# A change to a kernel

A Trainium2 kernel in Tile. Each change is traced through the code before it is run; then its result is given, and at the end why.

## The inputs

The reference program's inputs, by name, type and shape:

~~~text
x: float32 [8, 256, 256]
ctx_1024: float32 [8, 120, 256]
g_xattn: float32 [1]
g_ffn: float32 [1]
L0_xattn_w_q: float32 [256, 1024]
L0_xattn_w_kv: float32 [256, 2048]
L0_xattn_w_out: float32 [1024, 256]
L0_xattn_b_out: float32 [256]
L0_ffn_W1: float32 [8, 1024, 256]
L0_ffn_W2: float32 [8, 256, 1024]
L0_ffn_Wr: float32 [8, 256]
~~~

## The kernel

This version passes the check below.

~~~python
from contextlib import ExitStack
import concourse.bass as bass
import concourse.tile as tile
from concourse import mybir
from concourse.bass import ds, ts
from concourse.masks import make_identity
from concourse._compat import with_exitstack
F32 = mybir.dt.float32
AF = mybir.ActivationFunctionType
ALU = mybir.AluOpType
AX = mybir.AxisListType
P = 128
B, N, D = 8, 256, 256
M = 120
HEADS, DH = 16, 64
INNER = HEADS * DH
E, DFF = 8, 1024
T = B * N
NBLK = T // P
GB = 4
GT = GB * P
NG = NBLK // GB
DC = D // P
IC = INNER // P
FC = DFF // P
LN_EPS = 1e-5
QK_SCALE = DH**-0.5
@with_exitstack
def tile_gated_xattn_moe(
    ctx: ExitStack,
    tc: tile.TileContext,
    x: bass.AP,
    ctxT: bass.AP,
    g_xattn: bass.AP,
    g_ffn: bass.AP,
    w_q: bass.AP,
    w_kv: bass.AP,
    w_out: bass.AP,
    b_out: bass.AP,
    w1T: bass.AP,
    w2T: bass.AP,
    wrT: bass.AP,
    out: bass.AP,
):
    nc = tc.nc
    const = ctx.enter_context(tc.tile_pool(name="const", bufs=1))
    small = ctx.enter_context(tc.tile_pool(name="small", bufs=3))
    wexp = ctx.enter_context(tc.tile_pool(name="wexp", bufs=2))
    ps_big = ctx.enter_context(
        tc.tile_pool(name="ps_big", bufs=2, space=bass.MemoryType.PSUM)
    )
    ps_tr = ctx.enter_context(
        tc.tile_pool(name="ps_tr", bufs=2, space=bass.MemoryType.PSUM)
    )
    ps_mm = ctx.enter_context(
        tc.tile_pool(name="ps_mm", bufs=2, space=bass.MemoryType.PSUM)
    )
    ident = const.tile([P, P], F32, name="ident")
    make_identity(nc, ident)
    eps_t = const.tile([P, 1], F32, name="eps_t")
    nc.vector.memset(eps_t, LN_EPS)
    rank = const.tile([P, E], F32, name="rank")
    for e in range(E):
        nc.vector.memset(rank[:, e : e + 1], float(E - e))
    x_sb = const.tile([P, NBLK, D], F32, name="x_sb")
    x_v = x.rearrange("(n p) d -> p n d", p=P)
    xn2T = const.tile([P, DC, T], F32, name="xn2T")
    gate = const.tile([P, NBLK, E], F32, name="gate")
    wr_sb = const.tile([P, DC, E], F32, name="wr_sb")
    tg = const.tile([P, 2], F32, name="tg")
    bias_sb = const.tile([P, D], F32, name="bias_sb")
    def layer_norm_stats(blocks, tag):
        n = len(blocks)
        st = small.tile([P, n, nc.vector.BN_STATS_DIM], F32, tag="st", name=f"st_{tag}")
        mv = small.tile([P, n, nc.vector.BN_AGGR_DIM], F32, tag="mv", name=f"mv_{tag}", bufs=5)
        for i, blk in enumerate(blocks):
            nc.vector.bn_stats(st[:, i, :], x_sb[:, blk, :])
            nc.vector.bn_aggr(mv[:, i, :], st[:, i, :])
        sd = small.tile([P, n], F32, tag="sd", name=f"sd_{tag}")
        nc.scalar.activation(sd, mv[:, :, 1], AF.Sqrt, bias=eps_t)
        rstd = small.tile([P, n], F32, tag="rstd", name=f"rstd_{tag}", bufs=5)
        nc.vector.reciprocal(rstd, sd)
        return mv, rstd
    def layer_norm_T(dst, blocks, mv, rstd, pool, tag):
        trs = [
            ps_tr.tile([P, GB, P], F32, tag="tr", name=f"lnT_{tag}_{c}") for c in range(DC)
        ]
        for i, blk in enumerate(blocks):
            xn = pool.tile([P, D], F32, tag="xn", name=f"xn_{tag}_{i}")
            nc.vector.tensor_scalar(
                xn, x_sb[:, blk, :], mv[:, i, 0:1], rstd[:, i : i + 1],
                ALU.subtract, ALU.mult,
            )
            for c in range(DC):
                nc.tensor.transpose(trs[c][:, i, :], xn[:, ts(c, P)], ident)
        for c in range(DC):
            nc.vector.tensor_copy(dst[:, c, :], trs[c].rearrange("p n t -> p (n t)"))
    def router(g):
        pl = ps_mm.tile([P, 512], F32, tag="mm", name=f"pl_{g}")
        lg = pl[:, : GB * E].rearrange("p (n e) -> p n e", e=E)
        for i in range(GB):
            for c in range(DC):
                nc.tensor.matmul(
                    lg[:, i, :],
                    lhsT=xn2T[:, c, ts(g * GB + i, P)],
                    rhs=wr_sb[:, c, :],
                    start=(c == 0),
                    stop=(c == DC - 1),
                )
        def t3(tag):
            return small.tile([P, GB, E], F32, tag=tag, name=f"{tag}_{g}")
        def t2(tag):
            return small.tile([P, GB], F32, tag=tag, name=f"{tag}_{g}")
        def wide(t):
            return t.unsqueeze(2).to_broadcast([P, GB, E])
        rank3 = rank.unsqueeze(1).to_broadcast([P, GB, E])
        def pick(p, which):
            m = t2(f"m{which}")
            nc.vector.tensor_reduce(m, p, AX.X, ALU.max)
            sc = t3(f"sc{which}")
            nc.vector.tensor_tensor(sc, p, wide(m), ALU.is_equal)
            nc.vector.tensor_tensor(sc, sc, rank3, ALU.mult)
            s = t2(f"s{which}")
            nc.vector.tensor_reduce(s, sc, AX.X, ALU.max)
            oh = t3(f"oh{which}")
            nc.vector.tensor_tensor(oh, sc, wide(s), ALU.is_equal)
            return m, oh
        lmax = t2("lmax")
        nc.vector.tensor_reduce(lmax, lg, AX.X, ALU.max)
        p = t3("p")
        nc.vector.tensor_tensor(p, lg, wide(lmax), ALU.subtract)
        nc.scalar.activation(p, p, AF.Exp)
        m1, oh1 = pick(p, 1)
        p2 = t3("p2")
        nc.vector.tensor_scalar(p2, oh1, -2.0, None, ALU.mult)
        nc.vector.tensor_tensor(p2, p2, p, ALU.add)
        m2, oh2 = pick(p2, 2)
        den = t2("den")
        nc.vector.tensor_tensor(den, m1, m2, ALU.add)
        rden = t2("rden")
        nc.vector.reciprocal(rden, den)
        nc.vector.tensor_scalar(rden, rden, tg[:, 1:2], None, ALU.mult)
        nc.vector.tensor_tensor(oh1, oh1, oh2, ALU.add)
        nc.vector.tensor_tensor(oh1, oh1, p, ALU.mult)
        nc.vector.tensor_tensor(gate[:, ts(g, GB), :], oh1, wide(rden), ALU.mult)
    experts = {}
    def load_expert(e):
        w1 = wexp.tile([P, DC, DFF], F32, tag="w1", name=f"w1_{e}")
        nc.sync.dma_start(w1, w1T[e].rearrange("(c p) f -> p c f", p=P))
        w2 = wexp.tile([P, FC, D], F32, tag="w2", name=f"w2_{e}")
        nc.sync.dma_start(w2, w2T[e].rearrange("(c p) d -> p c d", p=P))
        experts[e] = (w1, w2)
    with tc.tile_pool(name="wattn", bufs=1) as wattn, tc.tile_pool(
        name="attn", bufs=2
    ) as ap:
        wq_sb = wattn.tile([P, DC, INNER], F32, name="wq_sb")
        wkv_sb = wattn.tile([P, DC, 2 * INNER], F32, name="wkv_sb")
        wo_sb = wattn.tile([P, IC, D], F32, name="wo_sb")
        ctxT_sb = wattn.tile([P, DC, B * M], F32, name="ctxT_sb")
        ctx_v = ctxT.rearrange("(c p) t -> p c t", p=P)
        wkv_v = w_kv.rearrange("(c p) f -> p c f", p=P)
        for g in range(NG):
            nc.sync.dma_start(x_sb[:, ts(g, GB), :], x_v[:, ts(g, GB), :])
        nc.scalar.dma_start(ctxT_sb, ctx_v)
        nc.scalar.dma_start(wkv_sb[:, :, :INNER], wkv_v[:, :, :INNER])
        nc.sync.dma_start(wq_sb, w_q.rearrange("(c p) f -> p c f", p=P))
        nc.scalar.dma_start(wkv_sb[:, :, INNER:], wkv_v[:, :, INNER:])
        for i, src in enumerate((g_xattn, g_ffn)):
            nc.gpsimd.dma_start(tg[:, i : i + 1], src.partition_broadcast(P))
        nc.gpsimd.dma_start(bias_sb, b_out.partition_broadcast(P))
        nc.sync.dma_start(wo_sb, w_out.rearrange("(c p) d -> p c d", p=P))
        nc.gpsimd.dma_start(wr_sb, wrT.rearrange("(c p) e -> p c e", p=P))
        load_expert(0)
        load_expert(1)
        ln1 = [
            layer_norm_stats(range(g * GB, (g + 1) * GB), f"a{g}") for g in range(NG)
        ]
        nc.scalar.activation(tg, tg, AF.Tanh)
        nc.vector.tensor_scalar(bias_sb, bias_sb, tg[:, 0:1], None, ALU.mult)
        MG = 2 * M
        def project(g):
            kT = ap.tile([P, IC, MG], F32, tag="kT", name=f"kT_{g}")
            for ci in range(0, IC, 2):
                pk = ps_mm.tile([P, 512], F32, tag="mm", name=f"pk_{g}_{ci}")
                for h in range(2):
                    for c in range(DC):
                        nc.tensor.matmul(
                            pk[:, ts(h, MG)],
                            lhsT=wkv_sb[:, c, ts(ci + h, P)],
                            rhs=ctxT_sb[:, c, ts(g, MG)],
                            start=(c == 0),
                            stop=(c == DC - 1),
                        )
                nc.vector.tensor_copy(
                    kT[:, ci : ci + 2, :].rearrange("p c m -> p (c m)"), pk[:, : 2 * MG]
                )
            vs = []
            for b in (2 * g, 2 * g + 1):
                v = ap.tile([M, INNER], F32, tag="v", name=f"v_{b}", bufs=3)
                for j in range(2):
                    pv = ps_mm.tile([P, 512], F32, tag="mm", name=f"pv_{b}_{j}")
                    for c in range(DC):
                        nc.tensor.matmul(
                            pv[:M, :],
                            lhsT=ctxT_sb[:, c, ts(b, M)],
                            rhs=wkv_sb[:, c, ds(INNER + j * 512, 512)],
                            start=(c == 0),
                            stop=(c == DC - 1),
                        )
                    nc.scalar.copy(v[:, ts(j, 512)], pv[:M, :])
                vs.append(v)
            xnT = ap.tile([P, DC, GT], F32, tag="xnT", name=f"xnT_{g}", bufs=1)
            layer_norm_T(xnT, range(g * GB, (g + 1) * GB), *ln1[g], ap, f"a{g}")
            nc.gpsimd.tensor_tensor(
                x_sb[:, ts(g, GB), :],
                x_sb[:, ts(g, GB), :],
                bias_sb.unsqueeze(1).to_broadcast([P, GB, D]),
                ALU.add,
            )
            qT = ap.tile([P, IC, GT], F32, tag="qT", name=f"qT_{g}", bufs=1)
            for ci in range(IC):
                pq = ps_mm.tile([P, 512], F32, tag="mm", name=f"pq_{g}_{ci}")
                for c in range(DC):
                    nc.tensor.matmul(
                        pq,
                        lhsT=wq_sb[:, c, ts(ci, P)],
                        rhs=xnT[:, c, :],
                        start=(c == 0),
                        stop=(c == DC - 1),
                    )
                nc.scalar.copy(qT[:, ci, :], pq)
            return qT, kT, vs
        def scores(u, qT, kT):
            b, o, nb = u
            bg = b % 2
            psc = ps_big.tile([P, 2, 512], F32, tag="big", name=f"psc_{b}_{o}_{nb}")
            for i in range(4):
                for j in range(2):
                    nc.tensor.matmul(
                        psc[:, j, ts(i, M)],
                        lhsT=qT[ts(j, DH), 4 * o + i, ds(bg * N + nb * P, P)],
                        rhs=kT[ts(j, DH), 4 * o + i, ts(bg, M)],
                        start=True,
                        stop=True,
                    )
            s4 = psc[:, :, : 4 * M].rearrange("p j (i m) -> p j i m", m=M)
            mx = small.tile([P, 8], F32, tag="mx", name=f"mx_{b}_{o}_{nb}")
            nc.vector.tensor_reduce(
                mx.rearrange("p (j i) -> p j i", i=4), s4, AX.X, ALU.max
            )
            pr = ap.tile([P, 8, M], F32, tag="pr", name=f"pr_{b}_{o}_{nb}", bufs=3)
            nc.vector.tensor_tensor(
                pr.rearrange("p (j i) m -> p j i m", i=4),
                s4,
                mx.rearrange("p (j i) -> p j i", i=4)
                .unsqueeze(3)
                .to_broadcast([P, 2, 4, M]),
                ALU.subtract,
            )
            nc.scalar.activation(pr, pr, AF.Exp, scale=QK_SCALE)
            sm = small.tile([P, 8], F32, tag="sm", name=f"sm_{b}_{o}_{nb}")
            nc.vector.tensor_reduce(sm, pr, AX.X, ALU.add)
            nc.vector.reciprocal(sm, sm)
            nc.gpsimd.tensor_tensor(
                pr, pr, sm.unsqueeze(2).to_broadcast([P, 8, M]), ALU.mult
            )
            return pr
        live = {}
        def finish(u, pr, v):
            b, o, nb = u
            if nb == 0:
                live["pT"] = ap.tile([M, 8, N], F32, tag="pT", name=f"pT_{b}_{o}")
            pT = live["pT"]
            for j in range(2):
                tr = ps_tr.tile([P, GB, P], F32, tag="tr", name=f"tr_{b}_{o}_{nb}_{j}")
                for i in range(4):
                    nc.tensor.transpose(tr[:M, i, :], pr[:, 4 * j + i, :], ident)
                nc.scalar.copy(pT[:, ts(j, 4), ts(nb, P)], tr[:M, :, :])
            if nb == 0:
                return
            if o == 0:
                live["oT"] = ap.tile([P, IC, N], F32, tag="oT", name=f"oT_{b}")
            oT = live["oT"]
            for h in range(2):
                po = ps_mm.tile([P, 2, N], F32, tag="mm", name=f"po_{b}_{o}_{h}")
                for k in range(2):
                    i = 2 * h + k
                    for j in range(2):
                        nc.tensor.matmul(
                            po[ts(j, DH), k, :],
                            lhsT=v[:, ts(2 * (4 * o + i) + j, DH)],
                            rhs=pT[:, 4 * j + i, :],
                            start=True,
                            stop=True,
                        )
                nc.vector.tensor_copy(oT[:, ds(4 * o + 2 * h, 2), :], po)
            if o == 0:
                return
            pw = ps_mm.tile([P, 2, D], F32, tag="mm", name=f"pw_{b}")
            for k in range(2):
                for ci in range(IC):
                    nc.tensor.matmul(
                        pw[:, k, :],
                        lhsT=oT[:, ci, ts(k, P)],
                        rhs=wo_sb[:, ci, :],
                        start=(ci == 0),
                        stop=(ci == IC - 1),
                    )
            nc.vector.scalar_tensor_tensor(
                x_sb[:, ts(b, 2), :], pw, tg[:, 0:1], x_sb[:, ts(b, 2), :],
                ALU.mult, ALU.add,
            )
            if b % 2 == 1:
                g = b // 2
                blocks = range(g * GB, (g + 1) * GB)
                st = layer_norm_stats(blocks, f"f{g}")
                layer_norm_T(xn2T[:, :, ts(g, GT)], blocks, *st, ap, f"f{g}")
                router(g)
        pending = None
        for g in range(NG):
            qT, kT, vs = project(g)
            for b in (2 * g, 2 * g + 1):
                for o in range(2):
                    for nb in range(2):
                        u = (b, o, nb)
                        pr = scores(u, qT, kT)
                        if pending is not None:
                            finish(*pending)
                        pending = (u, pr, vs[b % 2])
        finish(*pending)
    out_v = out.rearrange("(n p) d -> p n d", p=P)
    with tc.tile_pool(name="ffn", bufs=2) as fp:
        def up(e, g):
            w1 = experts[e][0]
            hT = fp.tile([P, FC, GT], F32, tag="hT", name=f"hT_{e}_{g}")
            for f in range(0, FC, 2):
                ph = ps_big.tile([P, 2, 512], F32, tag="big", name=f"ph_{e}_{g}_{f}")
                for k in range(2):
                    for c in range(DC):
                        nc.tensor.matmul(
                            ph[:, k, :],
                            lhsT=w1[:, c, ts(f + k, P)],
                            rhs=xn2T[:, c, ts(g, GT)],
                            start=(c == 0),
                            stop=(c == DC - 1),
                        )
                nc.scalar.activation(hT[:, f : f + 2, :], ph, AF.Silu)
            return hT
        def down(e, g, hT):
            w2 = experts[e][1]
            for half in range(2):
                pool, tag = ((ps_mm, "mm"), (ps_tr, "tr"))[half]
                py = pool.tile([P, 2, D], F32, tag=tag, name=f"py_{e}_{g}_{half}")
                for k in range(2):
                    i = 2 * half + k
                    for f in range(FC):
                        nc.tensor.matmul(
                            py[:, k, :],
                            lhsT=hT[:, f, ts(i, P)],
                            rhs=w2[:, f, :],
                            start=(f == 0),
                            stop=(f == FC - 1),
                        )
                for k in range(2):
                    blk = g * GB + 2 * half + k
                    nc.vector.scalar_tensor_tensor(
                        x_sb[:, blk, :], py[:, k, :], gate[:, blk, e : e + 1],
                        x_sb[:, blk, :], ALU.mult, ALU.add,
                    )
            if e == E - 1:
                nc.sync.dma_start(out_v[:, ts(g, GB), :], x_sb[:, ts(g, GB), :])
        pending = None
        for e in range(E):
            for g in range(NG):
                hT = up(e, g)
                if pending is not None:
                    down(*pending)
                    if g == 0 and e + 1 < E:
                        load_expert(e + 1)
                pending = (e, g, hT)
        down(*pending)
def kernel(**inputs):
    import numpy as _np
    import concourse.bacc as _bacc
    import concourse.tile as _tile
    from concourse import mybir as _mybir
    from concourse.bass_utils import run_bass_kernel_spmd as _run
    a = {name: _np.asarray(v) for name, v in inputs.items()}
    laid_out = {
        "x": a["x"].reshape(T, D),
        "ctxT": a["ctx_1024"].reshape(B * M, D).transpose(1, 0),
        "g_xattn": a["g_xattn"],
        "g_ffn": a["g_ffn"],
        "w_q": a["L0_xattn_w_q"],
        "w_kv": a["L0_xattn_w_kv"],
        "w_out": a["L0_xattn_w_out"],
        "b_out": a["L0_xattn_b_out"],
        "w1T": a["L0_ffn_W1"].transpose(0, 2, 1),
        "w2T": a["L0_ffn_W2"].transpose(0, 2, 1),
        "wrT": a["L0_ffn_Wr"].transpose(1, 0),
    }
    nc = _bacc.Bacc("TRN2", target_bir_lowering=False, num_devices=1)
    arrays, args = {}, []
    for name, v in laid_out.items():
        v = _np.ascontiguousarray(v)
        arrays[f"in_{name}_dram"] = v
        args.append(
            nc.dram_tensor(
                f"in_{name}_dram", v.shape, _mybir.dt.from_np(v.dtype), kind="ExternalInput"
            ).ap()
        )
    args.append(
        nc.dram_tensor(
            "out_0_dram", (T, D), _mybir.dt.from_np(_np.dtype("float32")), kind="ExternalOutput"
        ).ap()
    )
    with _tile.TileContext(nc) as tc:
        tile_gated_xattn_moe(tc, *args)
    r = _run(nc, [arrays], core_ids=[0])
    return r.results[0]["out_0_dram"].reshape(B, N, D)
~~~

## The check

Each version is built for the chip and then run in the instruction-level simulator with its race detector on. The run must end, and the outputs must be finite and agree with the reference within bounds. A version can fail by a data race, a semaphore race, a deadlock, NaN or inf, wrong values, a read of memory that it has not written, or a refusal by the build. The simulator fills memory that was never written with NaN and refuses most reads of bytes that still belong to an earlier tile. Tile gives a tile its slot at its first write; tiles of one tag take their slots in the order in which the code first writes them, while other ready work may be reordered; a deadlock over slots is found when the kernel is built.

## Change 1, to the kernel above

~~~diff
--- before.py
+++ after.py
@@ -6,6 +6,7 @@
 from concourse.masks import make_identity
 from concourse._compat import with_exitstack
 F32 = mybir.dt.float32
+I32 = mybir.dt.int32
 AF = mybir.ActivationFunctionType
 ALU = mybir.AluOpType
 AX = mybir.AxisListType
@@ -23,6 +24,12 @@
 DC = D // P
 IC = INNER // P
 FC = DFF // P
+XW = 272
+XID = D + E
+LASTS = E
+FULLS = 2 * NBLK - 1
+SURE = FULLS - (E - 1)
+NOWHERE = E * T
 LN_EPS = 1e-5
 QK_SCALE = DH**-0.5
 @with_exitstack
@@ -45,7 +52,6 @@
     nc = tc.nc
     const = ctx.enter_context(tc.tile_pool(name="const", bufs=1))
     small = ctx.enter_context(tc.tile_pool(name="small", bufs=3))
-    wexp = ctx.enter_context(tc.tile_pool(name="wexp", bufs=2))
     ps_big = ctx.enter_context(
         tc.tile_pool(name="ps_big", bufs=2, space=bass.MemoryType.PSUM)
     )
@@ -55,6 +61,8 @@
     ps_mm = ctx.enter_context(
         tc.tile_pool(name="ps_mm", bufs=2, space=bass.MemoryType.PSUM)
     )
+    routed = tc.dram_tile([E * T + P, XW], F32, name="routed")
+    acc = tc.dram_tile([T + P, D], F32, name="acc")
     ident = const.tile([P, P], F32, name="ident")
     make_identity(nc, ident)
     eps_t = const.tile([P, 1], F32, name="eps_t")
@@ -62,10 +70,24 @@
     rank = const.tile([P, E], F32, name="rank")
     for e in range(E):
         nc.vector.memset(rank[:, e : e + 1], float(E - e))
-    x_sb = const.tile([P, NBLK, D], F32, name="x_sb")
     x_v = x.rearrange("(n p) d -> p n d", p=P)
-    xn2T = const.tile([P, DC, T], F32, name="xn2T")
-    gate = const.tile([P, NBLK, E], F32, name="gate")
+    before = const.tile([P, P], F32, name="before")
+    nc.gpsimd.memset(before, 1.0)
+    nc.gpsimd.affine_select(
+        before, before, [[1, P]], ALU.is_gt, 0.0, base=0, channel_multiplier=-1
+    )
+    ones = const.tile([P, P], F32, name="ones")
+    nc.gpsimd.memset(ones, 1.0)
+    tally = const.tile([P, NBLK + 1, E], F32, name="tally")
+    nc.vector.memset(tally[:, 0, :], 0.0)
+    first_row = const.tile([P, E], F32, name="first_row")
+    for e in range(E):
+        nc.vector.memset(first_row[:, e : e + 1], float(e * T))
+    number = const.tile([P, NBLK], I32, name="number")
+    nc.gpsimd.iota(number, [[P, NBLK]], base=0, channel_multiplier=1)
+    empty = const.tile([P, XW], F32, name="empty")
+    nc.vector.memset(empty, 0.0)
+    nc.gpsimd.iota(empty[:, XID : XID + 1].bitcast(I32), [[0, 1]], base=T, channel_multiplier=1)
     wr_sb = const.tile([P, DC, E], F32, name="wr_sb")
     tg = const.tile([P, 2], F32, name="tg")
     bias_sb = const.tile([P, D], F32, name="bias_sb")
@@ -81,12 +103,15 @@
         rstd = small.tile([P, n], F32, tag="rstd", name=f"rstd_{tag}", bufs=5)
         nc.vector.reciprocal(rstd, sd)
         return mv, rstd
-    def layer_norm_T(dst, blocks, mv, rstd, pool, tag):
+    def layer_norm_T(dst, blocks, mv, rstd, pool, tag, rows=None):
         trs = [
             ps_tr.tile([P, GB, P], F32, tag="tr", name=f"lnT_{tag}_{c}") for c in range(DC)
         ]
         for i, blk in enumerate(blocks):
-            xn = pool.tile([P, D], F32, tag="xn", name=f"xn_{tag}_{i}")
+            if rows is None:
+                xn = pool.tile([P, D], F32, tag="xn", name=f"xn_{tag}_{i}")
+            else:
+                xn = rows[:, i, :D]
             nc.vector.tensor_scalar(
                 xn, x_sb[:, blk, :], mv[:, i, 0:1], rstd[:, i : i + 1],
                 ALU.subtract, ALU.mult,
@@ -95,14 +120,15 @@
                 nc.tensor.transpose(trs[c][:, i, :], xn[:, ts(c, P)], ident)
         for c in range(DC):
             nc.vector.tensor_copy(dst[:, c, :], trs[c].rearrange("p n t -> p (n t)"))
-    def router(g):
+    sends = []
+    def router(g, xn2T, rows):
         pl = ps_mm.tile([P, 512], F32, tag="mm", name=f"pl_{g}")
         lg = pl[:, : GB * E].rearrange("p (n e) -> p n e", e=E)
         for i in range(GB):
             for c in range(DC):
                 nc.tensor.matmul(
                     lg[:, i, :],
-                    lhsT=xn2T[:, c, ts(g * GB + i, P)],
+                    lhsT=xn2T[:, c, ts(i, P)],
                     rhs=wr_sb[:, c, :],
                     start=(c == 0),
                     stop=(c == DC - 1),
@@ -135,24 +161,66 @@
         nc.vector.tensor_scalar(p2, oh1, -2.0, None, ALU.mult)
         nc.vector.tensor_tensor(p2, p2, p, ALU.add)
         m2, oh2 = pick(p2, 2)
+        both = t3("both")
+        nc.vector.tensor_tensor(both, oh1, oh2, ALU.add)
+        for i in range(GB):
+            n = g * GB + i
+            nc.vector.tensor_tensor(
+                tally[:, n + 1, :], tally[:, n, :], both[:, i, :], ALU.add
+            )
+        pp = ps_mm.tile([P, 512], F32, tag="mm", name=f"pp_{g}")
+        nc.tensor.matmul(
+            pp[:, : GB * E],
+            lhsT=before,
+            rhs=both.rearrange("p n e -> p (n e)"),
+            start=True,
+            stop=False,
+        )
+        nc.tensor.matmul(
+            pp[:, : GB * E],
+            lhsT=ones,
+            rhs=tally[:, ts(g, GB), :].rearrange("p n e -> p (n e)"),
+            start=False,
+            stop=True,
+        )
         den = t2("den")
         nc.vector.tensor_tensor(den, m1, m2, ALU.add)
         rden = t2("rden")
         nc.vector.reciprocal(rden, den)
         nc.vector.tensor_scalar(rden, rden, tg[:, 1:2], None, ALU.mult)
-        nc.vector.tensor_tensor(oh1, oh1, oh2, ALU.add)
-        nc.vector.tensor_tensor(oh1, oh1, p, ALU.mult)
-        nc.vector.tensor_tensor(gate[:, ts(g, GB), :], oh1, wide(rden), ALU.mult)
-    experts = {}
-    def load_expert(e):
-        w1 = wexp.tile([P, DC, DFF], F32, tag="w1", name=f"w1_{e}")
-        nc.sync.dma_start(w1, w1T[e].rearrange("(c p) f -> p c f", p=P))
-        w2 = wexp.tile([P, FC, D], F32, tag="w2", name=f"w2_{e}")
-        nc.sync.dma_start(w2, w2T[e].rearrange("(c p) d -> p c d", p=P))
-        experts[e] = (w1, w2)
+        nc.vector.tensor_tensor(both, both, p, ALU.mult)
+        nc.vector.tensor_tensor(rows[:, :, D : D + E], both, wide(rden), ALU.mult)
+        nc.vector.tensor_copy(
+            rows[:, :, XID : XID + 1].bitcast(I32), number[:, ts(g, GB)].unsqueeze(2)
+        )
+        place = t3("place")
+        nc.vector.tensor_tensor(
+            place,
+            pp[:, : GB * E].rearrange("p (n e) -> p n e", e=E),
+            first_row.unsqueeze(1).to_broadcast([P, GB, E]),
+            ALU.add,
+        )
+        for which, oh in enumerate((oh1, oh2)):
+            nc.vector.tensor_tensor(oh, oh, place, ALU.mult)
+            slot = small.tile([P, GB], I32, tag=f"slot{which}", name=f"slot{which}_{g}")
+            with nc.allow_low_precision("row numbers under 2**24, exact"):
+                nc.vector.tensor_reduce(slot, oh, AX.X, ALU.add)
+            for i in range(GB):
+                send = nc.gpsimd.indirect_dma_start(
+                    out=routed[:, :],
+                    out_offset=bass.IndirectOffsetOnAxis(ap=slot[:, i : i + 1], axis=0),
+                    in_=rows[:, i, :],
+                    in_offset=None,
+                )
+                for other in sends:
+                    tc.declare_no_dep(
+                        send.ins, other.ins, reason="each row of a list is sent once"
+                    )
+                sends.append(send)
     with tc.tile_pool(name="wattn", bufs=1) as wattn, tc.tile_pool(
         name="attn", bufs=2
     ) as ap:
+        x_sb = wattn.tile([P, NBLK, D], F32, name="x_sb")
         wq_sb = wattn.tile([P, DC, INNER], F32, name="wq_sb")
         wkv_sb = wattn.tile([P, DC, 2 * INNER], F32, name="wkv_sb")
         wo_sb = wattn.tile([P, IC, D], F32, name="wo_sb")
@@ -170,8 +238,13 @@
         nc.gpsimd.dma_start(bias_sb, b_out.partition_broadcast(P))
         nc.sync.dma_start(wo_sb, w_out.rearrange("(c p) d -> p c d", p=P))
         nc.gpsimd.dma_start(wr_sb, wrT.rearrange("(c p) e -> p c e", p=P))
-        load_expert(0)
-        load_expert(1)
+        for e in range(E):
+            nc.scalar.dma_start(
+                routed[ts(e, T), :].rearrange("(n p) w -> p n w", p=P),
+                empty.unsqueeze(1).to_broadcast([P, NBLK, XW]),
+            )
+        nc.scalar.dma_start(routed[ds(NOWHERE, P), :], empty)
+        nc.scalar.dma_start(acc[ds(T, P), :], empty[:, :D])
         ln1 = [
             layer_norm_stats(range(g * GB, (g + 1) * GB), f"a{g}") for g in range(NG)
         ]
@@ -314,8 +387,14 @@
                 g = b // 2
                 blocks = range(g * GB, (g + 1) * GB)
                 st = layer_norm_stats(blocks, f"f{g}")
-                layer_norm_T(xn2T[:, :, ts(g, GT)], blocks, *st, ap, f"f{g}")
-                router(g)
+                nc.sync.dma_start(
+                    acc[ts(g, GT), :].rearrange("(n p) d -> p n d", p=P),
+                    x_sb[:, ts(g, GB), :],
+                )
+                xn2T = ap.tile([P, DC, GT], F32, tag="xn2T", name=f"xn2T_{g}", bufs=1)
+                rows = wattn.tile([P, GB, XW], F32, tag="rows", name=f"rows_{g}", bufs=2)
+                layer_norm_T(xn2T, blocks, *st, ap, f"f{g}", rows)
+                router(g, xn2T, rows)
         pending = None
         for g in range(NG):
             qT, kT, vs = project(g)
@@ -328,57 +407,176 @@
                             finish(*pending)
                         pending = (u, pr, vs[b % 2])
         finish(*pending)
-    out_v = out.rearrange("(n p) d -> p n d", p=P)
-    with tc.tile_pool(name="ffn", bufs=2) as fp:
-        def up(e, g):
-            w1 = experts[e][0]
-            hT = fp.tile([P, FC, GT], F32, tag="hT", name=f"hT_{e}_{g}")
-            for f in range(0, FC, 2):
-                ph = ps_big.tile([P, 2, 512], F32, tag="big", name=f"ph_{e}_{g}_{f}")
-                for k in range(2):
-                    for c in range(DC):
-                        nc.tensor.matmul(
-                            ph[:, k, :],
-                            lhsT=w1[:, c, ts(f + k, P)],
-                            rhs=xn2T[:, c, ts(g, GT)],
-                            start=(c == 0),
-                            stop=(c == DC - 1),
-                        )
-                nc.scalar.activation(hT[:, f : f + 2, :], ph, AF.Silu)
+    with tc.tile_pool(name="wexp", bufs=1) as wexp, tc.tile_pool(
+        name="ffn", bufs=2
+    ) as fp:
+        w1_sb = wexp.tile([P, E, DC, DFF], F32, name="w1_sb")
+        w2_sb = wexp.tile([P, E, FC, D], F32, name="w2_sb")
+        for e in range(E):
+            nc.sync.dma_start(w1_sb[:, e], w1T[e].rearrange("(c p) f -> p c f", p=P))
+            nc.sync.dma_start(w2_sb[:, e], w2T[e].rearrange("(c p) d -> p c d", p=P))
+        def row(tag, n, dtype=F32):
+            return small.tile([P, n], dtype, tag=tag, name=tag, bufs=1)
+        pc = ps_mm.tile([P, 512], F32, tag="mm", name="pc")
+        nc.tensor.matmul(
+            pc[:, :E], lhsT=ones, rhs=tally[:, NBLK, :], start=True, stop=True
+        )
+        tiles_i = row("tiles_i", E, I32)
+        nc.vector.tensor_scalar(tiles_i, pc[:, :E], float(P - 1), None, ALU.add)
+        nc.vector.tensor_scalar(tiles_i, tiles_i, 7, None, ALU.arith_shift_right)
+        full = row("full", E)
+        nc.vector.tensor_scalar(full, tiles_i, -1.0, 0.0, ALU.add, ALU.max)
+        last_row = row("last_row", E, I32)
+        nc.vector.scalar_tensor_tensor(
+            last_row, full, float(P), first_row, ALU.mult, ALU.add
+        )
+        upto = row("upto", E)
+        one8 = row("one8", E)
+        nc.vector.memset(one8, 1.0)
+        nc.vector.tensor_tensor_scan(upto, one8, full, 0.0, ALU.mult, ALU.add)
+        at = row("at", FULLS)
+        nc.gpsimd.iota(
+            at, [[1, FULLS]], base=-FULLS, channel_multiplier=0,
+            allow_small_or_imprecise_dtypes=True,
+        )
+        nc.vector.tensor_scalar(at, at, upto[:, E - 1 : E], None, ALU.add)
+        past = small.tile([P, FULLS, E], F32, tag="past", name="past", bufs=1)
+        skipped = small.tile([P, FULLS, E], F32, tag="skipped", name="skipped", bufs=1)
+        shape = [P, FULLS, E]
+        nc.vector.tensor_tensor(
+            past,
+            upto.unsqueeze(1).to_broadcast(shape),
+            at.unsqueeze(2).to_broadcast(shape),
+            ALU.is_le,
+        )
+        nc.vector.tensor_tensor(
+            skipped, past, full.unsqueeze(1).to_broadcast(shape), ALU.mult
+        )
+        expert = row("expert", FULLS)
+        nc.vector.tensor_reduce(expert, past, AX.X, ALU.add)
+        expert_i = row("expert_i", FULLS, I32)
+        nc.vector.tensor_copy(expert_i, expert)
+        before_it = row("before_it", FULLS)
+        nc.vector.tensor_reduce(before_it, skipped, AX.X, ALU.add)
+        nc.vector.tensor_tensor(before_it, at, before_it, ALU.subtract)
+        nc.vector.tensor_scalar(before_it, before_it, float(P), None, ALU.mult)
+        nc.vector.scalar_tensor_tensor(
+            expert, expert, float(T), before_it, ALU.mult, ALU.add
+        )
+        used = row("used", FULLS)
+        nc.vector.tensor_scalar(used, at, 0.0, None, ALU.is_ge)
+        nc.vector.tensor_scalar(expert, expert, float(-NOWHERE), None, ALU.add)
+        nc.vector.tensor_tensor(expert, expert, used, ALU.mult)
+        full_row = row("full_row", FULLS, I32)
+        nc.vector.tensor_scalar(full_row, expert, float(NOWHERE), None, ALU.add)
+        def load(i):
+            xt = fp.tile([P, XW], F32, tag="xt", name=f"xt_{i}", bufs=6)
+            if i < LASTS:
+                start = nc.sync.value_load(
+                    last_row[0:1, i : i + 1], min_val=0, max_val=NOWHERE - P
+                )
+            else:
+                j = i - LASTS
+                start = nc.sync.value_load(
+                    full_row[0:1, j : j + 1], min_val=0, max_val=NOWHERE
+                )
+            nc.sync.dma_start(xt, routed[ds(start, P), :])
+            return xt
+        def weights(i, xt):
+            if i < LASTS:
+                return w1_sb[:, i], w2_sb[:, i], xt[:, D + i : D + i + 1]
+            j = i - LASTS
+            e = nc.vector.value_load(expert_i[0:1, j : j + 1], min_val=0, max_val=E - 1)
+            w1 = fp.tile([P, DC, DFF], F32, tag="w1", name=f"w1_{i}")
+            nc.vector.tensor_copy(
+                w1.rearrange("p c f -> p (c f)"),
+                w1_sb[:, ds(e, 1)].rearrange("p e c f -> p (e c f)"),
+            )
+            w2 = fp.tile([P, FC, D], F32, tag="w2", name=f"w2_{i}")
+            nc.vector.tensor_copy(
+                w2.rearrange("p c d -> p (c d)"),
+                w2_sb[:, ds(e, 1)].rearrange("p e c d -> p (e c d)"),
+            )
+            gate = fp.tile([P, 1], F32, tag="gate", name=f"gate_{i}", bufs=4)
+            nc.vector.tensor_copy(gate, xt[:, D : D + E][:, ds(e, 1)])
+            return w1, w2, gate
+        def turn(i, xt):
+            tr = ps_tr.tile([P, DC, P], F32, tag="tr", name=f"xtT_{i}")
+            for c in range(DC):
+                nc.tensor.transpose(tr[:, c, :], xt[:, ts(c, P)], ident)
+            xT = fp.tile([P, DC, P], F32, tag="xT", name=f"xT_{i}", bufs=3)
+            nc.vector.tensor_copy(xT, tr)
+            return xT
+        def up(i, xT, w1):
+            ph = ps_big.tile([P, FC, P], F32, tag="big", name=f"ph_{i}")
+            for f in range(FC):
+                for c in range(DC):
+                    nc.tensor.matmul(
+                        ph[:, f, :],
+                        lhsT=w1[:, c, ts(f, P)],
+                        rhs=xT[:, c, :],
+                        start=(c == 0),
+                        stop=(c == DC - 1),
+                    )
+            hT = fp.tile([P, FC, P], F32, tag="hT", name=f"hT_{i}")
+            nc.scalar.activation(hT, ph, AF.Silu)
             return hT
-        def down(e, g, hT):
-            w2 = experts[e][1]
-            for half in range(2):
-                pool, tag = ((ps_mm, "mm"), (ps_tr, "tr"))[half]
-                py = pool.tile([P, 2, D], F32, tag=tag, name=f"py_{e}_{g}_{half}")
-                for k in range(2):
-                    i = 2 * half + k
-                    for f in range(FC):
-                        nc.tensor.matmul(
-                            py[:, k, :],
-                            lhsT=hT[:, f, ts(i, P)],
-                            rhs=w2[:, f, :],
-                            start=(f == 0),
-                            stop=(f == FC - 1),
-                        )
-                for k in range(2):
-                    blk = g * GB + 2 * half + k
-                    nc.vector.scalar_tensor_tensor(
-                        x_sb[:, blk, :], py[:, k, :], gate[:, blk, e : e + 1],
-                        x_sb[:, blk, :], ALU.mult, ALU.add,
-                    )
-            if e == E - 1:
-                nc.sync.dma_start(out_v[:, ts(g, GB), :], x_sb[:, ts(g, GB), :])
-        pending = None
-        for e in range(E):
-            for g in range(NG):
-                hT = up(e, g)
+        last_add = []
+        def down(i, hT, w2, gate, xt):
+            py = ps_mm.tile([P, 512], F32, tag="mm", name=f"py_{i}")
+            for f in range(FC):
+                nc.tensor.matmul(
+                    py[:, :D],
+                    lhsT=hT[:, f, :],
+                    rhs=w2[:, f, :],
+                    start=(f == 0),
+                    stop=(f == FC - 1),
+                )
+            y = fp.tile([P, D], F32, tag="y", name=f"y_{i}", bufs=3)
+            nc.vector.tensor_scalar(y, py[:, :D], gate, None, ALU.mult)
+            sure = i >= N_TILES - SURE
+            add = nc.gpsimd.indirect_dma_start(
+                out=out[:, :] if sure else acc[:, :],
+                out_offset=bass.IndirectOffsetOnAxis(
+                    ap=xt[:, XID : XID + 1].bitcast(I32), axis=0
+                ),
+                in_=y,
+                in_offset=None,
+                compute_op=ALU.add,
+            )
+            if last_add:
+                tc.add_manual_dep(
+                    add.ins,
+                    last_add[-1].ins.name,
+                    mybir.DependencyInfo(
+                        mybir.DependencyClass.Sync, mybir.DependencyReason.DATA
+                    ),
+                    reason="sums of one token",
+                )
+            last_add.append(add)
+            if i == N_TILES - SURE - 1:
+                move = nc.sync.dma_start(out, acc[:T, :])
+                last_add.append(move)
+        N_TILES = LASTS + FULLS
+        AHEAD = 4
+        xts = {i: load(i) for i in range(AHEAD)}
+        ready, pending = {}, None
+        with tc.manual_schedule(engines={mybir.EngineType.PE}):
+            for i in range(N_TILES):
+                if i == 0:
+                    ready[0] = (turn(0, xts[0]), weights(0, xts[0]))
+                if i + AHEAD < N_TILES:
+                    xts[i + AHEAD] = load(i + AHEAD)
+                xT, (w1, w2, gate) = ready.pop(i)
+                if i + 1 < N_TILES:
+                    nxt = xts[i + 1]
+                    w = weights(i + 1, nxt)
+                    ready[i + 1] = (turn(i + 1, nxt), w)
+                hT = up(i, xT, w1)
                 if pending is not None:
                     down(*pending)
-                    if g == 0 and e + 1 < E:
-                        load_expert(e + 1)
-                pending = (e, g, hT)
-        down(*pending)
+                pending = (i, hT, w2, gate, xts.pop(i))
+            down(*pending)
 def kernel(**inputs):
     import numpy as _np
     import concourse.bacc as _bacc
~~~

### Trace

1. The diff by hunk.
- Constants: `XW = 272`, `XID = 264`, `LASTS = 8`, `FULLS = 31`, `SURE = 24`, `NOWHERE = 16384`.
- The early `wexp` pool goes. DRAM tiles `routed` [16512, 272] and `acc` [2176, 256] arrive.
- `x_sb`, `xn2T`, `gate` leave `const`. `before`, `ones`, `tally`, `first_row`, `number`, `empty` arrive.
- `layer_norm_T` can write into `rows[:, i, :D]`.
- `router` counts positions in PSUM tile `pp`, fills `rows`, and scatters `rows[:, i, :]` into `routed`.
- `x_sb` moves to `wattn`. `routed` and the tail of `acc` are filled from `empty`.
- `finish` stores `x_sb` to `acc` and allocates `xn2T` (bufs 1) and `rows` (bufs 2).
- The expert phase holds all weights in SBUF, builds row tables, and runs 39 tiles with scatter-adds into `acc` or `out`.

2. Who writes each column of `rows`? The tile is [128, 4, 272]. The writers under that name are:
- `tensor_scalar(xn, ...)` with `xn = rows[:, i, :D]`: columns 0..255.
- `tensor_tensor(rows[:, :, D : D + E], both, wide(rden), ALU.mult)`: columns 256..263.
- `tensor_copy(rows[:, :, XID : XID + 1].bitcast(I32), ...)`: column 264.

Columns 265..271 have no writer. The memset over 272 columns is on `empty`, a different tile. The send reads `in_=rows[:, i, :]`, all 272 columns, so 7 × 4 = 28 bytes per partition are read unwritten.

3. What do those bytes hold per group? `rows_0` and `rows_1` take the two slots of the tag in `wattn`, a pool open since the start. Nothing wrote there, so the pad holds the NaN fill. `rows_2` reuses the slot of `rows_0`, and `rows_3` that of `rows_1`. In `rows_2` columns 265..271 were never written by any tile. Whether the simulator counts them as still belonging to `rows_0` is not printed. Either way the read covers bytes that the current tile has not written, and the check lists such a read as a failure. The first case in the order of the code is g = 0, i = 0, `which = 0`. Downstream, `xt` receives these columns, but `turn` reads 0..255, `weights` 256..263 and `down` 264. The NaN therefore stops in `routed` and `xt` and does not reach `out`.

4. SBUF in the attention phase, bytes per partition.
- `const`: ident 512, eps 32, rank 32, before 512, ones 512, tally 544, first_row 32, number 64, empty 1088, wr 64, tg 32, bias 1024. About 4.4 KiB.
- `wattn`: x_sb 16384, wq 8192, wkv 16384, wo 8192, ctxT 7680, rows 8704. Total 65536.
- `attn`: kT 15360, v 12288, xnT 4096, xn 2048, qT 16384, pr 11520, pT 16384, oT 16384, xn2T 4096. Total 98560.

With `small` the sum is near 175 KiB. The Trainium skill, "SBUF — State Buffer", puts the usable space near 208 KiB, so this fits.

5. SBUF in the expert phase. `w1_sb` is 8·2·1024·4 = 65536 and `w2_sb` is 8·8·256·4 = 65536. `ffn` holds xt 6528, w1 16384, w2 16384, gate 128, xT 3072, hT 8192, y 3072, which gives 53760. The sum is 184832, about 180.5 KiB. `const` adds 4.4 KiB and `small` roughly 10 KiB (`past` and `skipped` 992 each, router tags at most 384 each). About 195 KiB, over 10 KiB under the limit.

6. PSUM. `pp` and `pc` share tag `mm`. `pl_g` is last read by the subtract into `p`, before `pp_g` is written, so two slots suffice. `pp` opens with `start=True` and the second matmul adds over the same 32 columns. `ph` is [128, 8, 128] fp32, 4 KiB, the same size as `psc`. Group f ends with `stop` at c = 1 before group f+1 starts; the start clears bits, not data, so finished chunks survive. The bank total stays 4 + 2 + 2 = 8.

7. Positions. `before[q, p]` is 1 for p − q > 0, so the first matmul counts earlier tokens of the block. `ones` against `tally[:, n]` counts all earlier blocks; `tally[:, 0]` is memset and `tally[:, n+1]` written before the matmul reads it. A token picks two distinct experts, so each row e·2048 + position is unique and below 16384. That uniqueness backs `declare_no_dep` among sends. The edge from the `empty` fill to each send is kept.

8. Row tables. Counts c_e sum to 4096. `full` = ceil(c_e/128) − 1, clamped at 0. Its sum S is below 32, so at most 31. The sum of ceilings is at least 32, so S ≥ 24. `at` = j − 31 + S. With S = 27, slots j = 0..3 are negative and map to `NOWHERE`, where `past` is all zero and `expert_i` is 0. Slot j = 4 has `at` = 0; j = 30 has `at` = 26 < `upto[7]`, so the expert is at most 7. The Trainium skill does not say how the fp32 to int32 write of `tiles_i` rounds; its input is a whole number, so it is exact.

9. Targets of the adds. `N_TILES - SURE` = 15. Tiles 0..14 add into `acc`, whose rows 2048..2175 take the empty rows with id T + p. Tile 15 has j = 7, `at` = S − 24 ≥ 0, so tiles 15..38 are full with ids below 2048, inside `out`. `move` is traced after add 14, which writes `acc`, and is appended to `last_add`, so add 15 carries a Sync edge to it. Ids within one tile are distinct, which the Trainium skill, "DMA: Bandwidth & Descriptors", requires of a scatter. Consecutive adds are chained by `add_manual_dep`.

10. Slots. `xt` has 6: load(i+4) is traced in trip i while tiles i−1..i+3 are live, six in all; xt(i−2) was released by down(i−2) in trip i−1. `w2` has 2 and starts at tile 8. In trip 9 the copy of `w2_10` needs the slot of `w2_8`, freed by the matmuls of down(8), traced later in that trip. PE order is turn(10), up(9), down(8). The transposes of turn(10) need only `xt_10` and a `tr` slot. up(9) needs `xT_9` and `w1_9` from trip 8. `py_8` takes the slot of `py_6`, freed by `y_6` in trip 7. PE reaches down(8) without any vector instruction behind the `w2_10` copy, so no cycle forms.

11. Builder matters. For `manual_schedule`, the `value_load` register use (39 on sync, 31 on vector) and the int32 outputs, no printed line shows an illegal operand. GpSimd touches no PSUM.

12. Weighing. Space, banks, indices, ordering and slots close. The fault certain on every schedule is the send of `rows[:, i, :]`, whose columns 265..271 no instruction writes, met first at group 0 and again on the reused slots at groups 2 and 3. A refusal by the build would come earlier, but no printed line shows a ground for it. The forecast is a failure by a read of unwritten memory.

Verdict before the run: it reads memory that it has not written, or goes out of bounds (chance of passing: 17 in 100).

### Result

The version read memory that it had not written, or went out of bounds.

~~~text
RuntimeError: Attempt to read data for sbuf tensor rows_0_766 (id: 95) accessed memory that's partially uninitialized
~~~

## Trying a fix

Steps 2 and 3 found this fault. In the message, `rows_0` is the group 0 tile; 766 and id 95 are the tool's own numbers. "Partially uninitialized" matches the unwritten columns 265..271 that the send of `rows[:, i, :]` reads. Each group's tile needs that pad written.

~~~diff
--- before.py
+++ after.py
@@ -394,4 +394,5 @@
                 xn2T = ap.tile([P, DC, GT], F32, tag="xn2T", name=f"xn2T_{g}", bufs=1)
                 rows = wattn.tile([P, GB, XW], F32, tag="rows", name=f"rows_{g}", bufs=2)
+                nc.vector.memset(rows[:, :, XID + 1 :], 0.0)
                 layer_norm_T(xn2T, blocks, *st, ap, f"f{g}", rows)
                 router(g, xn2T, rows)
~~~

The memset covers columns 265..271 of all four blocks, and the other writers cover 0..264, so each send reads a complete row in every group. It takes no space; it only becomes the first write of `rows`, waiting for the sends of two groups earlier. The main risk is a fault hidden until now, in the scatters, the register loads or the chained adds of the expert phase. Chance of passing: 72 in 100.

The patched version passed the check.

The run confirms that writing the pad removes the refused read, and no second fault showed in the simulator (the patched version was not run on a chip). The patch removes the refused read with one memset per group and gives up no part of the change. It only quiets the check: by the code no later instruction uses the padding, so the values that reach `out` are the same with or without the memset. By the code, `XW = 265` would be another place to mend, since columns 0..264 are all written; no run tested it.

## Why change 1 failed

The deciding rule comes from the message and the check: a DMA's SBUF source that is partially uninitialized is refused, whether or not the bytes are used later. The earlier kernel had neither `rows` nor the sends, so no padded row was ever read whole. By the code, only the checker objects: `turn`, `weights` and `down` read columns 0..264 of `xt` (not run on a chip).

The trace in hindsight. Steps 2 and 3 hold, and step 2 decided the case; the message confirms group 0 as the place. Step 3's "i = 0, `which = 0`" is likely; the message names only the tile. Its doubt about the reused slots of `rows_2` and `rows_3` stays open, since the failing run stopped earlier and the patched version writes the pad in every group. Its claim that the NaN stays out of `out` was not run. Step 9 assumed the direction of `add_manual_dep`; the patched version passed with those lines unchanged. The trace named no second fault, and none showed.

To carry over. When a change packs fields into a padded row tile and a DMA or an engine reads the whole row, list the writers of that tile column by column against the width that is read. A memset of another tile of the same width does not cover the padding.
